# A change to a kernel

A Trainium2 kernel in raw Bass. Each change is traced through the code before it is run; then its result is given, and at the end why.

## The inputs

The reference program's inputs, by name, type and shape:

~~~text
x: float32 [128, 128, 512]
adj: bool [128, 128, 128]
L0_gnn_map_w: float32 [512, 512]
L0_gnn_map_b: float32 [512]
L0_gnn_q_w: float32 [512, 512]
L0_gnn_q_b: float32 [512]
L0_gnn_k_w: float32 [512, 512]
L0_gnn_k_b: float32 [512]
L0_gnn_gcn_map_w: float32 [512, 512]
L0_gnn_gcn_map_b: float32 [512]
L0_gnn_gcn_W: float32 [64, 64]
L1_gnn_Wq: float32 [512, 256]
L1_gnn_Wk: float32 [512, 256]
L1_gnn_Wv: float32 [512, 256]
L1_gnn_Wo: float32 [256, 512]
L1_gnn_bo: float32 [512]
~~~

## The kernel

This version passes the check below. Parts that the changes do not touch are left out, as marked.

~~~python
import math
from contextlib import ExitStack
import concourse.bass as bass
from concourse import mybir
F32 = mybir.dt.float32
U32 = mybir.dt.uint32
BF16 = mybir.dt.bfloat16
F16 = mybir.dt.float16
U8 = mybir.dt.uint8
ALU = mybir.AluOpType
ACT = mybir.ActivationFunctionType
AX_X = mybir.AxisListType.X
AX_XY = mybir.AxisListType.XY
RED = bass.bass_isa.ReduceOp
P = 128
UNROLL = 8
NAMED = 14
MAP, MAP_B, GM, QW, KW, L_FIRST = 0, 4, 5, 8, 9, 10
M, M_OUT, V, V_OUT, Q, K, LQ, LK, WO, LV, LV_OUT = range(11)
# ... lines 20 to 27 left out
BOUND_MIN = 1e-30
SQUARE_MIN = 1e-36
HALF_EXPONENT = 2.0 ** 64
EXPONENT = 0x7F800000
# ... lines 32 to 38 stand in the diff
PREP_BANKS = 4
LATE = 2
LATE_UNITS = (
    (-2, "s1a"), (-2, "s1b"), (-2, "wo"), (-2, "lv"), (-1, "lq"), (-1, "lk"), (0, "lv"), (-1, "o1e"), (0, "s1a"), (0, "s1b"),
    (-1, "o1o"), (1, "lq"), (1, "lk"), (-1, "wo"), (2, "s1a"), (2, "s1b"), (1, "o1e"), (1, "o1o"), (0, "wo"), (2, "lv"),
    (1, "wo"), (3, "o1e"), (2, "wo"), (3, "o1o"), (3, "wo"), (4, "wo"),
# ... lines 45 to 47 left out
        self.bank, self.before, self.full, self.last = bank, before, full, last
# ... lines 49 to 82 left out
def wait(engine, sem, count):
    if isinstance(count, int) and count <= 0:
        return
    engine.wait_ge(sem, count)
def settle(engine, sem, loop):
    if loop is not None:
        engine.sem_inc(sem, 1)
# ... lines 90 to 94 left out
def build(nc, x, adj, map_w, map_b, q_w, q_b, k_w, k_b, gcn_map_w, gcn_map_b, gcn_W, Wq, Wk, Wv, Wo, bo, out):
    B, S, D = x.shape
    assert S == P and B % UNROLL == 0
    H = D // gcn_W.shape[0]
    DK = D // H
    C = D // P
# ... lines 101 to 107 left out
    Slot.units = place_units(B)
    with ExitStack() as ctx:
        def sb(name, shape, dt=F32):
            return ctx.enter_context(nc.sbuf_tensor(name, shape, dt))
        def sem(name):
            return ctx.enter_context(nc.semaphore(name))
        w_m = [sb(f"w_m_{s}", [P, C, D], F16) for s in ("hi", "lo")]
        w_q = [sb(f"w_q_{s}", [P, C, D], F16) for s in ("hi", "lo")]
        w_k = [sb(f"w_k_{s}", [P, C, D], F16) for s in ("hi", "lo")]
        w_v = [sb(f"w_v_{s}", [P, C, D], F16) for s in ("hi", "lo")]
# ... lines 118 to 121 left out
        ident = sb("ident", [P, P])
        head_sel = sb("head_sel", [P, C, H], BF16)
        minus_half = sb("minus_half", [P, 2])
        plus_half = sb("plus_half", [P, 2 * H])
# ... lines 126 to 132 stand in the diff
        v_scale = sb("v_scale", [P, 2])
        v_unscale = sb("v_unscale", [P, 2])
        v_unkept = sb("v_unkept", [P, 1])
        y_scale = sb("y_scale", [P, 1])
        col_map_b = sb("col_map_b", [P, C])
        col_qb = sb("col_qb", [P, C])
        col_kb = sb("col_kb", [P, C])
        col_gb = sb("col_gb", [P, C])
# ... lines 141 to 146 left out
        bias_v = sb("bias_v", [P, D])
# ... lines 148 to 150 left out
        xa = sb("xa", [P, 2, D])
# ... lines 152 to 158 left out
        h_hl = sb("h_hl", [P, 2, 2, D], F16)
# ... lines 160 to 168 left out
        q_sb, k_sb = qk_sb[:, 0], qk_sb[:, 1]
        q_hl, k_hl = qk_hl[:, 0], qk_hl[:, 1]
# ... lines 171 to 206 left out
        rstd0 = sb("rstd0", [P, 2])
        shift0 = sb("shift0", [P, 2])
# ... lines 209 to 215 left out
        norm = sb("norm", [P, 2 * H])
# ... lines 217 to 233 left out
        k_in = sem("k_in")
# ... lines 235 to 237 left out
        cols_in = sem("cols_in")
        map_b_in = sem("map_b_in")
# ... lines 240 to 242 left out
        prep_full = sem("prep_full")
# ... lines 244 to 248 left out
        x_in = [sem(f"x_in{i}") for i in range(2)]
# ... lines 250 to 267 left out
        ln0_step = sem("ln0_step")
        h_done = sem("h_done")
# ... lines 270 to 285 left out
        h_hi = sem("h_hi")
# ... lines 287 to 293 left out
        q_hi = sem("q_hi")
# ... lines 295 to 301 left out
        largest_done = sem("largest_done")
        square_sum = sem("square_sum")
        peak_done = sem("peak_done")
        limit_step = sem("limit_step")
# ... lines 306 to 321 left out
        st_q = e_ec[:, :, :, :].rearrange("p a h n -> p (a h n)").rearrange("p (c n) -> p c n", c=C)
        st_k = h1_t[:, :, :, :, :, :].rearrange("p g a s c n -> p (g a s c n)").bitcast(F32).rearrange("p (c n) -> p c n", c=C)
        st_gcn = qk_hl[:, :, :, :, :].rearrange("p a s c n -> p (a s c n)").bitcast(F32).rearrange("p (c n) -> p c n", c=C)
        st_l = [(h1_sb[:, :, :], Wo, w_o, WO),
                (x1[:, 4:6, :].rearrange("p a (c n) -> p (a c) n", c=2), Wq, w_lq, LQ),
# ... lines 327 to 336 stand in the diff
            full = PREP.index((kind, part)) + 1
            if kind == "turn_m":
                return unit_ps[:, part], None, 0, full
            if kind in SMALL:
                return s_ps[:, 0].rearrange("p b n -> p (b n)"), prep_out[0], SMALL.index(kind), full
            place = STAGED.index(kind) * C + part
            bank = (s_ps[:, 1].rearrange("p b n -> p (b n)"), c_ps[:, 0], c_ps[:, 1])[place % 3]
            return bank, prep_out[1 + place % 3], place // 3, full
        block = ctx.enter_context(nc.Block())
        @block.sync
        def _(sp):
            def load_columns(dst, src, loaded):
                for c in range(C):
                    cols = slice(c * P, (c + 1) * P)
                    sp.dma_start(dst[:, :, cols], src[:, cols].rearrange("(c p) n -> p c n", p=P)).then_inc(loaded[c], 16)
# ... lines 352 to 368 stand in the diff
            def turn_o1(s):
                if s.has(-5):
                    sp.wait_ge(o1_lo, s.at(lambda t: t - 5 + 1))
# ... lines 372 to 387 left out
            def turn_p1(s, behind):
                if s.has(-behind):
                    sp.wait_ge(p1_lo, s.at(lambda t: t - behind + 1))
                    settle(sp, settled_sp, s.i)
                    if s.has(-behind - 2):
                        sp.wait_ge(unit_full, s.unit("o1e" if behind == 4 else "o1o", back=1).full)
# ... lines 394 to 397 left out
            def turn_e(s, part, ready):
                if s.has(0):
                    sp.wait_ge(ready, s.at(lambda t: t + 1))
                    settle(sp, settled_sp, s.i)
                    wait(sp, av_full, s.at(lambda t: t if t != B - 1 else t - 1))
# ... lines 403 to 423 left out
            def turn_x(s):
                for a in range(2):
                    if s.has(3 + a):
                        sp.wait_ge(h_lo, s.at(lambda t: t + 3 + a + 1))
                        settle(sp, settled_sp, s.i)
                        if s.has(0):
                            sp.wait_ge(unit_full, s.unit("vb", back=3).full)
                        settle(sp, settled_sp, s.i)
                        sp.dma_start_transpose(h_t[:, (s.n + 3) // 2 % 2, a].rearrange("p s c n -> p (s c) n"),
                                               h_hl[:, a].rearrange("p s n -> p (s n)")).then_inc(h_in, 16)
            def load_x(s):
                for a in range(2):
                    if s.has(5 + a):
# ... lines 437 to 439 left out
                        sp.dma_start(xa[:, a, :], x[s.graph(5 + a)]).then_inc(x_in[a], 16)
# ... lines 441 to 464 left out
            first = Slot(-3, None, B)
# ... lines 466 to 503 left out
            for i in range(2):
                sp.wait_ge(y_out[i], 16 * (B // 2))
        @block.gpsimd
        def _(pool):
            nc.gpsimd.memset(gcn_bd[:, :], 0.0).then_inc(consts, 1)
            nc.gpsimd.memset(ident[:, :], 0.0).then_inc(consts, 1)
# ... lines 510 to 567 left out
            def x_lower(s):
                for a in range(2):
                    if s.has(3 + a):
                        pool.wait_ge(h_hi, s.at(lambda t: t + 3 + a + 1))
                        nc.gpsimd.tensor_tensor(h_hl[:, a, 1, :], xa[:, a, :], h_hl[:, a, 0, :],
                                                ALU.subtract).then_inc(h_lo, 1)
            def q_lower(s, half):
                if s.has(1):
                    pool.wait_ge(q_hi, s.at(lambda t: t + 1 + half + 1))
# ... lines 577 to 598 left out
            def norm_rows(s):
                if s.has(1):
                    u = s.unit("norm")
                    pool.wait_ge(unit_out[u.bank], u.before + 1)
                    nc.gpsimd.tensor_tensor(norm[:, :], sq_sum[:, :], plus_half[:, :], ALU.pow).then_inc(norm_done, 1)
                    if s.has(-1):
                        pool.wait_ge(unit_full, s.unit("nt", back=2).full)
                    pool.wait_ge(norm_done, s.at(lambda t: (t + 1) // 2 + 1))
                    parts = norm_parts[:, 0:P].rearrange("p (a k x) -> p a k x", a=2, k=H)
                    rows = norm[:, :].rearrange("p (a x) -> p a x", a=2)
                    nc.gpsimd.tensor_copy(parts[:, :, 1:4, :], rows.unsqueeze(2).broadcast_to([P, 2, 3, 2 * C])).then_inc(norm_split, 1)
                    pool.wait_ge(norm_split, s.at(lambda t: 2 * ((t + 1) // 2) + 1))
                    nc.gpsimd.tensor_tensor(parts[:, :, 0:5:4, :], rows.unsqueeze(2).broadcast_to([P, 2, 2, 2 * C]),
                                            parts[:, :, 1, :].unsqueeze(2).broadcast_to([P, 2, 2, 2 * C]),
                                            ALU.subtract).then_inc(norm_split, 1)
# ... lines 614 to 630 left out
            def norm_l0(s):
                if s.has(4):
                    before = s.at(lambda t: 4 * ((t + 4) // 2))
                    pool.wait_ge(mv0_done, s.at(lambda t: t + 4 + 2))
                    wait(pool, h_done, s.at(lambda t: t + 4))
                    settle(pool, settled_pool, s.i)
                    nc.gpsimd.tensor_scalar(ve0[:, :], mv0[:, :, 1], LN_EPS, 1.0 / (H_SCALE * H_SCALE), ALU.add, ALU.mult).then_inc(ln0_step, 1)
                    nc.gpsimd.tensor_scalar(nm0[:, :], mv0[:, :, 0], -1.0, None, ALU.mult).then_inc(ln0_step, 1)
                    pool.wait_ge(ln0_step, before + 2)
                    nc.gpsimd.tensor_tensor(rstd0[:, :], ve0[:, :], minus_half[:, 0:2], ALU.pow).then_inc(ln0_step, 1)
                    pool.wait_ge(ln0_step, before + 3)
                    nc.gpsimd.tensor_tensor(shift0[:, :], nm0[:, :], rstd0[:, :], ALU.mult).then_inc(ln0_step, 1)
            def slot(s):
# ... lines 644 to 656 left out
                else:
# ... lines 658 to 666 left out
                    norm_l0(s)
            norm_l0(Slot(-4, None, B))
            x_lower(Slot(-3, None, B))
            pool.wait_ge(consts, 7)
# ... lines 671 to 685 stand in the diff
            h1_lower(a)
            v_lower(a)
            norm_l1(a)
# ... lines 689 to 715 left out
        def _(act):
# ... lines 717 to 724 left out
            def scores_exp(s):
                if s.has(0):
                    wait(act, den_done, s.at(lambda t: t - 1))
                    act.wait_ge(mx_done, s.at(lambda t: t + 1))
                    nc.scalar.activation(neg_mx[:, :], mx[:, :], ACT.Copy, bias=LOG_EXP_SCALE, scale=-SCALE).then_inc(neg_mx_done, 1)
                    act.wait_ge(neg_mx_done, s.at(lambda t: t + 1))
                    exp_rows(e_of(s), neg_mx[:, :], H, e_done, row_sum[:, s.n % 2, :])
            def l1_exp(s, behind):
                if s.has(-behind):
                    b = (s.n - behind) % 2
                    act.wait_ge(lmx_done, s.at(lambda t: t - behind + 1))
                    nc.scalar.activation(neg_lmx[:, b, :], lmx[:, b, :], ACT.Copy, bias=LOG_EXP_SCALE, scale=-SCALE).then_inc(neg_lmx_done, 1)
# ... lines 737 to 740 left out
                    nc.scalar.activation(p1_hl[:, b, 0], p1_sb[:, b], ACT.Copy).then_inc(p1_hi, 1)
            def e_upper(s):
                if s.has(0):
# ... lines 744 to 746 left out
                    nc.scalar.activation(e_hl_of(s)[:, 0], e_of(s)[:, :, :], ACT.Copy).then_inc(e_hi, 1)
            def v_upper(s, name, ahead):
                if s.has(ahead):
                    u = s.unit(name)
                    act.wait_ge(unit_out[u.bank], u.before + 1)
                    wait(act, av_full, s.at(lambda t: t + ahead - 3))
                    nc.scalar.activation(v_sb[:, 0, (s.n + ahead) % 4, :, 0:DK],
                                         v_rows_sb[:, s.n % 2 + ahead - 2, :].rearrange("p (h d) -> p h d", h=H),
                                         ACT.Copy).then_inc(v_hi, 1)
            def lv_upper(s):
                if s.has(-4):
                    u = s.unit("lv")
                    act.wait_ge(unit_full, u.full)
                    if s.has(-7):
                        act.wait_ge(unit_full, s.unit("o1o", back=3).full)
                    r = (s.n - 4) % 4
                    nc.scalar.activation(lv_sb[:, 0, r:r + 2, :, 0:DH],
                                         unit_ps[:, u.bank, :].rearrange("p (a h d) -> p a h d", a=2, h=H1),
                                         ACT.Copy, scale=v_scale[:, 1:2]).then_inc(lv_hi, 1)
            def h1_rows(s):
                if s.has(-1):
# ... lines 768 to 770 left out
                    nc.scalar.activation(h1_sb[:, a, :], x1[:, (s.n - 1) % 8, :], ACT.Relu, bias=shift1[:, 0:1],
                                         scale=rstd1[:, 0:1]).then_inc(h1_done, 1)
            def h1_upper(s):
                if s.has(-1):
# ... lines 775 to 777 left out
                    nc.scalar.activation(h1_hl[:, a, 0, :], h1_sb[:, a, :], ACT.Copy).then_inc(h1_hi, 1)
            def x_rows(s):
                if s.has(3):
                    act.wait_ge(ln0_step, s.at(lambda t: 4 * ((t + 3) // 2 + 1)))
                    for a in range(2):
                        act.wait_ge(x_in[a], s.at(lambda t: 16 * ((t + 3) // 2 + 1)))
                        nc.scalar.activation(xa[:, a, :], xa[:, a, :], ACT.Relu, bias=shift0[:, a:a + 1],
                                             scale=rstd0[:, a:a + 1]).then_inc(h_done, 1)
                    wait(act, h_in, s.at(lambda t: 16 * (t + 3)))
                    for a in range(2):
                        act.wait_ge(h_done, s.at(lambda t: t + 3 + a + 1))
                        nc.scalar.activation(h_hl[:, a, 0, :], xa[:, a, :], ACT.Copy).then_inc(h_hi, 1)
            def o1_upper(s, behind):
                if s.has(-behind):
# ... lines 792 to 794 left out
                    nc.scalar.activation(o_hl[:, 0, :], o1_sb[:, :], ACT.Copy).then_inc(o1_hi, 1)
            def qk_upper(s, name, src, dst, half, done):
                if s.has(1):
                    u = s.unit(f"{name}{2 * half}{2 * half + 1}")
                    act.wait_ge(unit_out[u.bank], u.before + 1)
                    wait(act, s_full, s.at(lambda t: t + 1))
                    c = slice(2 * half, 2 * half + 2)
                    nc.scalar.activation(dst[:, 0, c, :], src[:, c, :], ACT.Copy).then_inc(done, 1)
            def squares(s):
                if s.has(2):
                    u = s.unit("m23")
                    act.wait_ge(unit_out[u.bank], u.before + 1)
                    if s.has(0):
                        act.wait_ge(unit_full, s.unit("norm", back=1).full)
                    nc.scalar.activation(sq_t[:, :, :], m_sb[:, :, :], ACT.Square).then_inc(squared, 1)
            def m_upper(s):
                if s.has(2):
                    b = (s.n + 2) // 2 % 2
                    u = s.unit("m23")
                    act.wait_ge(unit_out[u.bank], u.before + 1)
                    wait(act, c_full, s.at(lambda t: t))
                    nc.scalar.activation(m_hl[:, b, 0], m_sb[:, :, :], ACT.Copy).then_inc(m_hi, 1)
            def lqk_upper(s, name, dst, k):
                if s.has(-3):
# ... lines 819 to 822 left out
                    nc.scalar.activation(dst[:, 0].rearrange("p c n -> p (c n)"), unit_ps[:, u.bank, :], ACT.Copy,
                                         scale=unscale[:, k:k + 1]).then_inc(lqk_hi, 1)
            def slot(s):
                if s.odd:
                    x_rows(s)
                    scores_exp(s)
                    o1_upper(s, 5)
                    qk_upper(s, "q", q_sb, q_hl, 0, q_hi)
                    qk_upper(s, "q", q_sb, q_hl, 1, q_hi)
                    e_upper(s)
                    o1_upper(s, 4)
                    qk_upper(s, "k", k_sb, k_hl, 0, k_hi)
                    lqk_upper(s, "lq", lq_hl, LQ)
                    qk_upper(s, "k", k_sb, k_hl, 1, k_hi)
                    lqk_upper(s, "lk", lk_hl, LK)
                    h1_rows(s)
                    h1_upper(s)
                else:
# ... lines 841 to 851 stand in the diff
                    h1_upper(s)
                    v_upper(s, "vb", 3)
            def split_upper(kind, dst, c, k, scaled):
                ps, _, _, full = prep_at(kind, c)
                act.wait_ge(scale_done, scaled)
                act.wait_ge(prep_full, full)
                nc.scalar.activation(dst[0][:, c, :], ps, ACT.Copy, scale=scale[:, k:k + 1]).then_inc(prep_hi, 1)
            def squares_of(src, n, junk):
                nc.scalar.activation(junk, src, ACT.Square, accum_out=largest[:, n:n + 1]).then_inc(square_sum, 1)
            def l1_weights_upper():
                act.wait_ge(scale_done, 5)
# ... lines 863 to 896 stand in the diff
            over_slots(act, B, slot)
            a, b, c, d, e, f, g = late_slots(B)
            scores_exp(a)
# ... lines 900 to 907 left out
            lqk_upper(b, "lq", lq_hl, LQ)
# ... lines 909 to 928 left out
        def _(dve):
            def scores_mask(s):
                if s.has(0):
                    dve.wait_ge(a_in[s.n % 4], s.at(lambda t: 16 * (t // 4 + 1)))
                    dve.wait_ge(s_full, s.at(lambda t: t + 1))
                    wait(dve, e_lo, s.at(lambda t: t if t != B - 1 else t - 1))
# ... lines 935 to 998 left out
            def v_features(s, name, a):
                if s.has(2 + a):
# ... lines 1001 to 1003 left out
                    nc.vector.scalar_tensor_tensor(out=v_rows_sb[:, a, :], in0=unit_ps[:, u.bank, :], scalar=v_scale[:, 0:1],
                                                   in1=bias_v[:, :], op0=ALU.mult, op1=ALU.add).then_inc(unit_out[u.bank], 1)
# ... lines 1006 to 1023 left out
            def x_stats(s):
                if s.has(4):
                    for a in range(2):
                        dve.wait_ge(x_in[a], s.at(lambda t: 16 * ((t + 4) // 2 + 1)))
                        nc.vector.bn_stats(stats0[:, a, :], xa[:, a, :]).then_inc(stats0_done, 1)
                    wait(dve, ln0_step, s.at(lambda t: 4 * ((t + 4) // 2)))
                    dve.wait_ge(stats0_done, s.at(lambda t: t + 4 + 2))
                    settle(dve, settled_dve, s.i)
                    for a in range(2):
                        nc.vector.bn_aggr(mv0[:, a, :], stats0[:, a, :]).then_inc(mv0_done, 1)
            def o1_rows(s, behind):
                if s.has(-behind):
# ... lines 1036 to 1041 left out
                    nc.vector.tensor_tensor(
                        o1_sb[:, :].rearrange("p (h d) -> p h d", h=H1), o1[:, :, 0:DH],
                        inv_lsum[:, :].unsqueeze(2).broadcast_to([P, H1, DH]), ALU.mult).then_inc(unit_out[u.bank], 1)
# ... lines 1045 to 1104 left out
                                                   in1=ybuf[:, s.n % 2, :], op0=ALU.mult,
                                                   op1=ALU.add).then_inc(unit_out[u.bank], 1)
            def slot(s):
                scores_mask(s)
# ... lines 1109 to 1142 stand in the diff
                    m_features(s, 1)
                    attended(s)
                    result(s)
                    x1_stats(s)
                    v_features(s, "va", 0)
                    x_stats(s)
                    lv_lower(s)
                    square_rest(s)
                    v_features(s, "vb", 1)
            def largest_of(n, src, axis):
                nc.vector.tensor_reduce(largest[:, n:n + 1], src, axis, ALU.max,
                                        apply_absolute_value=True).then_inc(largest_done, 1)
            def peaks(kind, n, k):
                ps, _, _, full = prep_at(kind, 0)
                dve.wait_ge(prep_full, full)
                nc.vector.tensor_reduce(peak[0:n, k:k + 1], ps[0:n, 0:P], AX_X, ALU.max).then_inc(peak_done, 1)
            def tops(kind):
                ps, out, _, full = prep_at(kind, 1)
                dve.wait_ge(prep_full, full)
                return ps[:, P:2 * P], out
            def scales(cols, step):
                dve.wait_ge(limit_step, step)
                nc.vector.reciprocal(scale[:, cols], limit[:, cols]).then_inc(limit_step, 1)
                dve.wait_ge(limit_step, step + 1)
                nc.vector.tensor_scalar(scale[:, cols], scale[:, cols], TOP, None, ALU.mult).then_inc(limit_step, 1)
# ... lines 1168 to 1177 left out
            def root_powers(cols, given, step):
                nc.vector.tensor_scalar(limit[:, cols], given, SQUARE_MIN, None, ALU.max).then_inc(limit_step, 1)
                dve.wait_ge(limit_step, step + 1)
                nc.vector.tensor_scalar(limit[:, cols].bitcast(U32), limit[:, cols].bitcast(U32), 1, EXPONENT,
                                        ALU.logical_shift_right, ALU.bitwise_and).then_inc(limit_step, 1)
                dve.wait_ge(limit_step, step + 2)
                nc.vector.tensor_scalar(limit[:, cols], limit[:, cols], HALF_EXPONENT, None, ALU.mult).then_inc(limit_step, 1)
            def scale_m():
                top, out = tops("top_m")
                nc.vector.tensor_reduce(limit[:, M:M + 1], top[:, 0:C], AX_X, ALU.max).then_inc(limit_step, 1)
                dve.wait_ge(limit_step, 1)
                nc.vector.scalar_tensor_tensor(out=limit[:, M_OUT:M_OUT + 1], in0=limit[:, M:M + 1], scalar=float(D),
                                               in1=top[:, C:C + 1], op0=ALU.mult, op1=ALU.add).then_inc(limit_step, 1)
                powers(slice(M, M_OUT + 1), 2)
                dve.sem_inc(scale_done, 1)
                dve.sem_inc(out, 1)
            def scale_m_out():
                nc.vector.tensor_scalar(m_up[:, :], scale[:, M_OUT:M_OUT + 1], 0.5, None, ALU.mult).then_inc(limit_step, 1)
                nc.vector.tensor_scalar(m_down[:, :], limit[:, M_OUT:M_OUT + 1], 2.0 / TOP, None, ALU.mult).then_inc(limit_step, 1)
                dve.wait_ge(limit_step, 8)
                nc.vector.tensor_tensor(m_factor[:, :], unscale[:, M:M + 1], m_up[:, :], ALU.mult).then_inc(limit_step, 1)
                nc.vector.tensor_scalar(bias_m[:, :], col_map_b[:, :], m_up[:, 0:1], None, ALU.mult).then_inc(limit_step, 1)
                nc.vector.tensor_scalar(least_norm[:, :], m_up[:, :], m_up[:, 0:1], COS_EPS * COS_EPS, ALU.mult,
# ... lines 1201 to 1207 stand in the diff
                                        ALU.mult).then_inc(limit_step, 1)
                nc.vector.tensor_scalar(limit[:, V_OUT:V_OUT + 1], v_top[:, 2:3], v_top[:, 1:2], float(DK), ALU.mult,
                                        ALU.mult).then_inc(limit_step, 1)
                dve.wait_ge(limit_step, 15)
                nc.vector.scalar_tensor_tensor(out=limit[:, V_OUT:V_OUT + 1], in0=limit[:, V:V + 1], scalar=float(D),
                                               in1=limit[:, V_OUT:V_OUT + 1], op0=ALU.mult,
                                               op1=ALU.add).then_inc(limit_step, 1)
                powers(slice(V, V_OUT + 1), 16)
                nc.vector.tensor_tensor(v_scale[:, 0:1], scale[:, V_OUT:V_OUT + 1], unscale[:, V:V + 1],
                                        ALU.mult).then_inc(limit_step, 1)
                nc.vector.tensor_scalar(v_unscale[:, 0:1], limit[:, V_OUT:V_OUT + 1], 1.0 / TOP, None,
                                        ALU.mult).then_inc(limit_step, 1)
                nc.vector.tensor_scalar(v_unkept[:, :], limit[:, V_OUT:V_OUT + 1], -1.0 / TOP, None,
                                        ALU.mult).then_inc(limit_step, 1)
# ... lines 1222 to 1229 stand in the diff
                dve.sem_inc(scale_done, 1)
            def scale_k():
                top, out = tops("top_k")
                root_powers(slice(K, K + 1), top[:, 0:1], 31)
                scales(slice(K, K + 1), 34)
                dve.sem_inc(out, 1)
                nc.vector.tensor_scalar(qk_factor[:, 1:2], limit[:, K:K + 1], m_down[:, 0:1], 1.0 / TOP, ALU.mult,
                                        ALU.mult).then_inc(limit_step, 1)
                dve.wait_ge(limit_step, 38)
                dve.sem_inc(scale_done, 1)
            def tops_l():
                top, out = tops("top_l")
                nc.vector.tensor_copy(l_top[:, :], top[:, 0:4]).then_inc(limit_step, 1)
                dve.wait_ge(limit_step, 39)
                dve.sem_inc(out, 1)
            def scale_l():
                root_powers(slice(LQ, LV + 1), l_top[:, :], 39)
# ... lines 1247 to 1258 left out
                dve.sem_inc(scale_done, 1)
            def split_lower(kind, dst, c, k, n):
                ps, out, _, _ = prep_at(kind, c)
                dve.wait_ge(prep_hi, n + c + 1)
                ins = nc.vector.scalar_tensor_tensor(out=dst[1][:, c, :], in0=ps, scalar=scale[:, k:k + 1],
                                                     in1=dst[0][:, c, :], op0=ALU.mult, op1=ALU.subtract)
                ins.then_inc(out or m_split, 1)
            def l1_weights_lower(n):
                src, _, lw, k = st_l[n]
                dve.wait_ge(lw_hi, n + 1)
                nc.vector.scalar_tensor_tensor(out=lw[1][:, :, :], in0=src, scalar=scale[:, k:k + 1],
                                               in1=lw[0][:, :, :], op0=ALU.mult,
                                               op1=ALU.subtract).then_inc(lw_done, 1)
            early, before_0 = Slot(-2, None, B), Slot(-1, None, B)
            x_stats(Slot(-4, None, B))
# ... lines 1274 to 1280 stand in the diff
            nc.vector.tensor_copy(gcn_bd_t[:, :], ps[:, 0:P]).then_inc(out, 1)
# ... lines 1282 to 1322 stand in the diff
            dve.wait_ge(ones_in, ONES)
            threshold_rows(before_0)
            dve.wait_ge(ones_in, ONES)
            over_slots(dve, B, slot)
            a, b, c, d, e, f, g = late_slots(B)
# ... lines 1328 to 1372 left out
        def _(pe):
            pe.wait_ge(consts, 7)
            def start_prep(kind, c=0):
                ps, out, before, _ = prep_at(kind, c)
                if out:
                    wait(pe, out, before)
                return ps
            def turn(kind, src, c):
                ps = start_prep(kind, c)
                for i in range(C):
                    ins = nc.tensor.transpose(ps[:, i * P:(i + 1) * P], src[:, i, c * P:(c + 1) * P], ident[:, :])
                ins.then_inc(prep_full, 1)
            def evicted(kind, parts=C):
# ... lines 1386 to 1398 stand in the diff
                turn("turn_m", st_map, c)
            pe.wait_ge(gcn_in, 32)
            nc.tensor.transpose(start_prep("turn_gcn")[:, 0:P], gcn_bd[:, :], ident[:, :]).then_inc(prep_full, 1)
            def make_v(c):
                ps = start_prep("make_v", c)
# ... lines 1404 to 1407 left out
                ins.then_inc(prep_full, 1)
# ... lines 1409 to 1469 left out
            def weighted_sums(s):
                if s.has(-1):
                    pe.wait_ge(et_last if s.n == B else et_in, 32 if s.n == B else s.at(lambda t: 32 * t))
# ... lines 1473 to 1533 left out
            def v_part(s, name, a):
                if s.has(2 + a):
                    ps = start_unit(s, name)
                    rows(ps, w_v, h_t[:, (s.n + 2) // 2 % 2, a]).then_inc(unit_full, 1)
# ... lines 1538 to 1547 left out
            def slot(s):
                if s.n == 3:
                    pe.wait_ge(lw_done, len(st_l))
                scores(s)
                cosines(s)
                if s.odd:
# ... lines 1554 to 1559 left out
                    qk_part(s, "k", w_k, 0)
                    lqk_part(s, "lq", w_lq)
                    qk_part(s, "k", w_k, 1)
# ... lines 1563 to 1565 left out
                else:
                    l1_scores(s)
                    m_part(s, 0)
                    m_part(s, 1)
                    weighted_sums(s)
                    output(s)
                    v_part(s, "va", 0)
# ... lines 1573 to 1610 stand in the diff
            over_slots(pe, B, slot)
            a, b, c, d, e, f, g = late_slots(B)
            scores(a)
            cosines(a)
# ... lines 1615 to 1621 left out
            lqk_part(b, "lq", w_lq)
# ... lines 1623 to 1659 left out
~~~

## The check

Each version is built for the chip and then run in the instruction-level simulator with its race detector on. The run must end, and the outputs must be finite and agree with the reference within bounds. A version can fail by a data race, a semaphore race, a deadlock, NaN or inf, wrong values, a read of memory that it has not written, or a refusal by the build. The simulator fills memory that was never written with NaN and refuses most reads of bytes that still belong to an earlier tile. The race detector takes semaphore waits and drains, with what follows from them, as order. Queue order serves between TensorE's matmuls and transposes, except in the row-tile case below; on another engine it does not order a compute instruction's write after an earlier compute instruction's read, whatever the distance. It also counts as data races, when nothing orders them, two engines on one PSUM bank and 32-partition quadrant, reads included; two matmuls from different row tiles of one tiling mode into one bank and quadrant; and two Pool instructions in which different Q7 cores both read or both write the same 16 partitions, the cores being counted from each operand's start partition. A wait on an engine's compute instruction covers its earlier compute instructions. Most reads of SBUF or PSUM bytes last written under another tensor's name are refused, padding included.

## Change 1, to the kernel above

~~~diff
--- before.py
+++ after.py
@@ -32,7 +32,7 @@
 B_MAX = 1 << 20
 UNITS = (
     (("s1a", -4), ("s1b", -4), ("m01", 2), ("m23", 2), ("wo", -5), ("va", 2), ("lv", -4), ("vb", 3)),
-    (("q01", 1), ("o1e", -5), ("q23", 1), ("o1o", -4), ("norm", 1), ("k01", 1), ("lq", -3), ("k23", 1), ("nt", 1), ("unused", B_MAX),
+    (("q01", 1), ("o1e", -5), ("q23", 1), ("o1o", -4), ("norm", 1), ("unused", B_MAX), ("k01", 1), ("lq", -3), ("k23", 1), ("nt", 1),
      ("lk", -3), ("wo", -5)),
 )
 BANKS = 4
@@ -126,7 +126,7 @@
         largest = sb("largest", [P, NAMED])
         peak = sb("peak", [P, NAMED])
         limit = sb("limit", [P, SCALED])
-        v_top = sb("v_top", [P, 4])
+        v_top = sb("v_top", [P, 3])
         l_top = sb("l_top", [P, 4])
         scale = sb("scale", [P, SCALED])
         unscale = sb("unscale", [P, SCALED])
@@ -327,10 +327,10 @@
                 (x1[:, 6:8, :].rearrange("p a (c n) -> p (a c) n", c=2), Wk, w_lk, LK),
                 (p1_sb[:, :, :, :].rearrange("p b h n -> p (b h n)").rearrange("p (c n) -> p c n", c=C), Wv, w_lv, LV)]
         PREP = ([("turn_m", c) for c in range(C)] + [("turn_gcn", 0), ("top_m", 0), ("top_m", 1)]
-                + [("make_v", c) for c in range(3)] + [("top_v", 0), ("top_v", 1), ("make_v", 3), ("bias_v", 0)]
-                + [("turn_q", c) for c in range(C)] + [("top_k", 0), ("top_k", 1)] + [("turn_k", c) for c in range(C)]
+                + [("make_v", c) for c in range(3)] + [("top_v", 0), ("top_v", 1), ("top_q", 0), ("top_q", 1), ("make_v", 3), ("bias_v", 0)]
+                + [("turn_q", c) for c in range(3)] + [("top_k", 0), ("turn_q", 3), ("top_k", 1)] + [("turn_k", c) for c in range(C)]
                 + [("top_l", 0), ("top_l", 1)])
-        SMALL = ("turn_gcn", "top_m", "top_v", "bias_v", "top_k", "top_l")
+        SMALL = ("turn_gcn", "top_m", "top_v", "top_q", "bias_v", "top_k", "top_l")
         STAGED = ("make_v", "turn_q", "turn_k")
         ONES = 14
         def prep_at(kind, part=0):
@@ -352,17 +352,18 @@
             def load_column(dst, src):
                 sp.dma_start(dst[:, :], src.rearrange("(c p) -> p c", p=P), allow_slow_non_contiguous=True).then_inc(cols_in, 16)
             def load_first_weights():
-                sp.dma_start(col_map_b[:, :], map_b.rearrange("(c p) -> p c", p=P),
-                             allow_slow_non_contiguous=True).then_inc(map_b_in, 16)
+                for dst, src in ((col_map_b, map_b), (col_gb, gcn_map_b)):
+                    sp.dma_start(dst[:, :], src.rearrange("(c p) -> p c", p=P),
+                                 allow_slow_non_contiguous=True).then_inc(map_b_in, 16)
                 sp.wait_ge(consts, 1)
                 for a in range(2):
                     sp.dma_start(gcn_bd[a * DK:(a + 1) * DK, a * DK:(a + 1) * DK], gcn_W).then_inc(gcn_in, 16)
                 load_columns(st_gcn, gcn_map_w, gm_in)
                 load_columns(st_q, q_w, q_in)
             def load_other_weights():
-                for dst, src in ((col_gb, gcn_map_b), (col_qb, q_b), (col_kb, k_b)):
+                sp.dma_start(st_k, k_w.rearrange("(c p) n -> p c n", p=P)).then_inc(k_in, 16)
+                for dst, src in ((col_qb, q_b), (col_kb, k_b)):
                     load_column(dst, src)
-                sp.dma_start(st_k, k_w.rearrange("(c p) n -> p c n", p=P)).then_inc(k_in, 16)
                 for dst, src, _, _ in st_l:
                     sp.dma_start(dst, src.rearrange("(c p) n -> p c n", p=P)).then_inc(l_in, 16)
                 sp.dma_start(bias_o[:, :], bo.rearrange("(a n) -> a n", a=1).broadcast_to([P, D])).then_inc(bo_in, 16)
@@ -671,15 +672,15 @@
             nc.gpsimd.tensor_copy(ident16[:, :], ident[:, :]).then_inc(ones_in, 1)
             threshold_constants()
             early, before_0 = Slot(-2, None, B), Slot(-1, None, B)
+            norm_l0(early)
             m_lower(early)
             squares_last(before_0)
-            norm_l0(early)
             x_lower(before_0)
             pool.wait_ge(scale_done, 2)
             keep_and_block(before_0)
             q_lower(before_0, 0)
+            norm_rows(before_0)
             q_lower(before_0, 1)
-            norm_rows(before_0)
             pool.wait_ge(bo_in, 16)
             over_slots(pool, B, slot)
             a, b, c, d, e, f, g = late_slots(B)
@@ -841,11 +842,11 @@
                     scores_exp(s)
                     l1_exp(s, 4)
                     e_upper(s)
-                    if s.n == 0:
-                        l1_weights_upper()
                     m_upper(s)
                     l1_exp(s, 3)
                     squares(s)
+                    if s.n == 0:
+                        l1_weights_upper()
                     v_upper(s, "va", 2)
                     lv_upper(s)
                     h1_rows(s)
@@ -863,34 +864,41 @@
                 for src, _, lw, k in st_l:
                     nc.scalar.activation(lw[0][:, :, :], src, ACT.Copy, scale=scale[:, k:k + 1]).then_inc(lw_hi, 1)
             early, before_0 = Slot(-2, None, B), Slot(-1, None, B)
-            x_rows(Slot(-3, None, B))
+            act.wait_ge(ln0_step, 4)
+            for a in range(2):
+                act.wait_ge(x_in[a], 16)
+                nc.scalar.activation(xa[:, a, :], xa[:, a, :], ACT.Relu, bias=shift0[:, a:a + 1],
+                                     scale=rstd0[:, a:a + 1]).then_inc(h_done, 1)
+                act.wait_ge(h_done, a + 1)
+                nc.scalar.activation(h_hl[:, a, 0, :], xa[:, a, :], ACT.Copy).then_inc(h_hi, 1)
+            for c in range(C):
+                split_upper("turn_m", w_m, c, M, 1)
             for c in range(C):
                 act.wait_ge(q_in[c], 16)
             squares_of(st_q, QW, w_q[0][:, :, :])
-            for c in range(C):
-                split_upper("turn_m", w_m, c, M, 1)
-            for c in range(C):
+            for c in range(3):
                 split_upper("make_v", w_v, c, V, 2)
-            m_upper(early)
-            squares(early)
             act.wait_ge(k_in, 16)
             squares_of(st_k, KW, w_k[0][:, :, :])
+            m_upper(early)
+            split_upper("make_v", w_v, 3, V, 2)
+            squares(early)
             act.wait_ge(square_sum, 1)
-            for c in range(3):
+            for c in range(C):
                 split_upper("turn_q", w_q, c, Q, 3)
             x_rows(before_0)
-            split_upper("turn_q", w_q, 3, Q, 3)
-            v_upper(early, "va", 2)
-            v_upper(early, "vb", 3)
+            act.wait_ge(square_sum, 2)
+            for c in range(3):
+                split_upper("turn_k", w_k, c, K, 4)
             qk_upper(before_0, "q", q_sb, q_hl, 0, q_hi)
-            qk_upper(before_0, "q", q_sb, q_hl, 1, q_hi)
-            act.wait_ge(square_sum, 2)
-            for c in range(C):
-                split_upper("turn_k", w_k, c, K, 4)
+            split_upper("turn_k", w_k, 3, K, 4)
             act.wait_ge(l_in, 16 * len(st_l))
             for n, (src, _, lw, _) in enumerate(st_l):
                 squares_of(src, L_FIRST + n, lw[0][:, :, :])
             act.wait_ge(square_sum, 2 + len(st_l))
+            qk_upper(before_0, "q", q_sb, q_hl, 1, q_hi)
+            v_upper(early, "va", 2)
+            v_upper(early, "vb", 3)
             qk_upper(before_0, "k", k_sb, k_hl, 0, k_hi)
             qk_upper(before_0, "k", k_sb, k_hl, 1, k_hi)
             act.wait_ge(ones_in, ONES)
@@ -1109,34 +1117,34 @@
                 if s.odd:
                     q_features(s, 0)
                     o1_rows(s, 5)
-                    if s.n == 1:
-                        l1_weights_lower(0)
                     q_features(s, 1)
                     gate(s)
-                    if s.n == 1:
-                        l1_weights_lower(1)
                     o1_rows(s, 4)
                     norm_sums(s)
                     attended(s)
                     k_features(s, 0)
+                    if s.n == 1:
+                        l1_weights_lower(0)
                     x1_stats(s)
                     k_lower(s, 0)
                     lqk_lower(s, "lq", lq_hl, LQ, 0)
                     if s.n == 1:
-                        l1_weights_lower(2)
+                        l1_weights_lower(1)
                     k_features(s, 1)
                     k_lower(s, 1)
                     threshold_rows(s)
                     lqk_lower(s, "lk", lk_hl, LK, 1)
-                    if s.n == 1:
-                        l1_weights_lower(3)
                     result(s)
                 else:
                     if s.n == 0:
                         scale_l()
+                    if s.n == 2:
+                        l1_weights_lower(2)
                     l1_mask(s, 4)
                     l1_max(s, 4)
                     m_features(s, 0)
+                    if s.n == 2:
+                        l1_weights_lower(3)
                     l1_mask(s, 3)
                     gate(s)
                     l1_max(s, 3)
@@ -1201,7 +1209,7 @@
                                         ALU.mult).then_inc(limit_step, 1)
             def scale_v():
                 top, out = tops("top_v")
-                nc.vector.tensor_copy(v_top[:, :], top[:, 0:4]).then_inc(limit_step, 1)
+                nc.vector.tensor_copy(v_top[:, :], top[:, 0:3]).then_inc(limit_step, 1)
                 dve.wait_ge(limit_step, 13)
                 dve.sem_inc(out, 1)
                 nc.vector.tensor_scalar(limit[:, V:V + 1], v_top[:, 0:1], v_top[:, 1:2], float(DK), ALU.mult,
@@ -1222,8 +1230,10 @@
                 dve.wait_ge(limit_step, 24)
                 dve.sem_inc(scale_done, 1)
             def scale_q():
-                root_powers(slice(Q, Q + 1), v_top[:, 3:4], 24)
+                top, out = tops("top_q")
+                root_powers(slice(Q, Q + 1), top[:, 0:1], 24)
                 scales(slice(Q, Q + 1), 27)
+                dve.sem_inc(out, 1)
                 nc.vector.tensor_scalar(qk_factor[:, 0:1], limit[:, Q:Q + 1], m_down[:, 0:1], 1.0 / TOP, ALU.mult,
                                         ALU.mult).then_inc(limit_step, 1)
                 dve.wait_ge(limit_step, 31)
@@ -1274,7 +1284,7 @@
             for c in range(C):
                 dve.wait_ge(map_in[c], 16)
                 largest_of(MAP + c, st_map[:, :, c * P:(c + 1) * P], AX_XY)
-            dve.wait_ge(map_b_in, 16)
+            dve.wait_ge(map_b_in, 32)
             largest_of(MAP_B, col_map_b[:, :], AX_X)
             ps, out, _, full = prep_at("turn_gcn")
             dve.wait_ge(prep_full, full)
@@ -1282,41 +1292,46 @@
             peaks("top_m", C + 1, 0)
             scale_m()
             for c in range(C):
-                split_lower("turn_m", w_m, c, M, 0)
-            scale_m_out()
-            for c in range(C):
                 dve.wait_ge(gm_in[c], 16)
-            dve.wait_ge(cols_in, 48)
             largest_of(GM, st_gcn, AX_XY)
             largest_of(GM + 1, gcn_bd[:, :], AX_X)
             largest_of(GM + 2, col_gb[:, :], AX_X)
-            peaks("top_v", 4, 1)
+            for c in range(C):
+                split_lower("turn_m", w_m, c, M, 0)
+                if c == 1:
+                    peaks("top_v", 3, 1)
+            scale_m_out()
             scale_v()
+            peaks("top_q", 1, 2)
+            for c in range(3):
+                split_lower("make_v", w_v, c, V, C)
             m_features(early, 0)
+            x_stats(early)
             m_features(early, 1)
-            for c in range(C):
-                split_lower("make_v", w_v, c, V, C)
             scale_q()
+            split_lower("make_v", w_v, 3, V, C)
             square_rest(early)
-            x_stats(early)
             ps, out, _, full = prep_at("bias_v")
             dve.wait_ge(prep_full, full)
             nc.vector.tensor_scalar(bias_v[:, :], ps, scale[:, V_OUT:V_OUT + 1], None, ALU.mult).then_inc(out, 1)
             dve.wait_ge(out, prep_at("bias_v")[2] + 1)
-            for c in range(C):
+            dve.wait_ge(cols_in, 32)
+            peaks("top_k", 1, 3)
+            for c in range(3):
                 split_lower("turn_q", w_q, c, Q, 2 * C)
             v_features(early, "va", 0)
+            split_lower("turn_q", w_q, 3, Q, 2 * C)
+            scale_k()
             v_features(early, "vb", 1)
-            peaks("top_k", 1, 2)
-            scale_k()
+            for c in range(3):
+                split_lower("turn_k", w_k, c, K, 3 * C)
             q_features(before_0, 0)
+            split_lower("turn_k", w_k, 3, K, 3 * C)
             q_features(before_0, 1)
-            for c in range(C):
-                split_lower("turn_k", w_k, c, K, 3 * C)
             norm_sums(before_0)
             k_features(before_0, 0)
+            peaks("top_l", 4, 4)
             k_lower(before_0, 0)
-            peaks("top_l", 4, 3)
             tops_l()
             k_features(before_0, 1)
             k_lower(before_0, 1)
@@ -1386,13 +1401,11 @@
                 for c in range(parts):
                     _, out, before, _ = prep_at(kind, c)
                     pe.wait_ge(out, before + 1)
-            def top_of(kind, first, n, k, ready, count):
-                ps = start_prep(kind, 0)
-                for sem_of, value in zip(ready, count):
-                    pe.wait_ge(sem_of, value)
-                nc.tensor.transpose(ps[0:n, 0:P], largest[:, first:first + n], ident[:, :]).then_inc(prep_full, 1)
+            def gather_top(kind, first, n):
+                nc.tensor.transpose(start_prep(kind, 0)[0:n, 0:P], largest[:, first:first + n], ident[:, :]).then_inc(prep_full, 1)
+            def spread_top(kind, n, k):
                 pe.wait_ge(peak_done, k + 1)
-                nc.tensor.matmul(ps[:, P:P + n], peak[0:n, k:k + 1].broadcast_to([n, P]), ident[0:n, 0:n],
+                nc.tensor.matmul(prep_at(kind, 1)[0][:, P:P + n], peak[0:n, k:k + 1].broadcast_to([n, P]), ident[0:n, 0:n],
                                  start=True, stop=True).then_inc(prep_full, 1)
             for c in range(C):
                 pe.wait_ge(map_in[c], 16)
@@ -1573,38 +1586,49 @@
                     l1_values(s)
                     v_part(s, "vb", 1)
             early, before_0 = Slot(-2, None, B), Slot(-1, None, B)
-            top_of("top_m", MAP, C + 1, 0, (largest_done,), (C + 1,))
+            pe.wait_ge(largest_done, C + 1)
+            gather_top("top_m", MAP, C + 1)
+            spread_top("top_m", C + 1, 0)
             pe.wait_ge(prep_out[0], 1)
             for c in range(3):
                 make_v(c)
+            pe.wait_ge(largest_done, C + 4)
+            gather_top("top_v", GM, 3)
+            spread_top("top_v", 3, 1)
             pe.wait_ge(m_split, C)
             m_part(early, 0)
-            top_of("top_v", GM, 4, 1, (largest_done, square_sum), (C + 4, 1))
+            pe.wait_ge(square_sum, 1)
+            gather_top("top_q", QW, 1)
             m_part(early, 1)
+            spread_top("top_q", 1, 2)
             make_v(3)
             ps = start_prep("bias_v")
             for c in range(C):
                 ins = nc.tensor.matmul(ps[:, c * P:(c + 1) * P], col_gb[:, c:c + 1].broadcast_to([P, P]), gcn_bd_t[:, :],
                                        start=True, stop=True)
             ins.then_inc(prep_full, 1)
+            for c in range(3):
+                turn("turn_q", st_q, c)
             evicted("make_v")
             v_part(early, "va", 0)
+            pe.wait_ge(square_sum, 2)
+            gather_top("top_k", KW, 1)
+            turn("turn_q", st_q, 3)
+            v_part(early, "vb", 1)
+            spread_top("top_k", 1, 3)
             for c in range(3):
-                turn("turn_q", st_q, c)
-            v_part(early, "vb", 1)
-            turn("turn_q", st_q, 3)
-            top_of("top_k", KW, 1, 2, (square_sum,), (2,))
+                turn("turn_k", st_k, c)
             evicted("turn_q")
             qk_part(before_0, "q", w_q, 0)
-            for c in range(3):
-                turn("turn_k", st_k, c)
+            turn("turn_k", st_k, 3)
             qk_part(before_0, "q", w_q, 1)
-            turn("turn_k", st_k, 3)
             norms(before_0)
             evicted("turn_k")
             qk_part(before_0, "k", w_k, 0)
-            top_of("top_l", L_FIRST, 4, 3, (square_sum,), (6,))
+            pe.wait_ge(square_sum, 2 + len(st_l))
+            gather_top("top_l", L_FIRST, 4)
             qk_part(before_0, "k", w_k, 1)
+            spread_top("top_l", 4, 4)
             pe.wait_ge(ones_in, ONES)
             turn_norms(before_0)
             pe.wait_ge(prep_out[0], len(SMALL))
~~~

### Trace

1. Hunks in order.
 - UNITS: "unused" moves ahead of k01, touching `unit_ps` banks and `unit_out`.
 - `v_top` goes from 4 to 3 columns.
 - PREP/SMALL: new top_q; top_k is split around turn_q 3.
 - SP: col_gb moves to `map_b_in`; st_k is loaded earlier.
 - Pool prologue: `norm_l0(early)` and `norm_rows` move earlier.
 - ACT: `l1_weights_upper` moves after squares; the prologue is reordered and x_rows(-3) inlined.
 - DVE: `l1_weights_lower` moves to slots 1 and 2; scale_v and scale_q change; the prologue is reordered.
 - PE: `top_of` becomes `gather_top` and `spread_top`; the prologue is reordered.

2. `prep_full`. PREP numbers are turn_m 1-4, turn_gcn 5, top_m 6-7, make_v 8-10, top_v 11-12, top_q 13-14, make_v3 15, bias_v 16, turn_q 17-19, top_k0 20, turn_q3 21, top_k1 22, turn_k 23-26, top_l 27-28. The PE order is the turns, top_m, three make_v, gather and spread top_v, gather top_q, spread top_q, make_v(3), bias_v, three turn_q, gather top_k, turn_q 3, spread top_k, four turn_k, gather and spread top_l. The two lists agree item by item.

3. The small bank and `prep_out[0]`. The "before" values are turn_gcn 0, top_m 1, top_v 2, top_q 3, bias_v 4, top_k 5, top_l 6. DVE increments run copy 1, scale_m 2, scale_v 3, scale_q 4, bias_v 5, scale_k 6, tops_l 7. PE ends with `len(SMALL)` = 7. Could scale_q release the bank while `top` is being read? `root_powers` reads it in its first instruction (step 25), and `scales` waits for 27 before `dve.sem_inc(out, 1)`. The read is over.

4. Could a split top collide with other PE work in that bank? Between gather and spread, PE writes `unit_ps` and c_ps only. The spread matmul waits `peak_done` k+1. Peaks are k = 0,1,2,3,4 for m,v,q,k,l on both engines, below NAMED = 14. `start=True` clears flags, not data, and the Trainium skill states that bits, not bytes, are cleared; nothing accumulates there.

5. `largest`. GM, GM+1, GM+2 are columns 5, 6, 7; MAP and MAP_B give five increments, so all three are in at C+4 = 8. gather_top("top_v", GM, 3) waits 8. QW = 8 comes from ACT's first squares_of, awaited by `square_sum` 1; KW by 2; the four L columns by 6. gcn_bd is read by DVE after the turn_gcn `prep_full`, and PE waited `gcn_in` 32 before that. col_gb: two DMAs on `map_b_in`, wait 32, the full sum. PE reads col_gb for bias_v after `largest_done` 8, which follows that wait. `cols_in` now totals 32 and DVE waits 32 before q_features. Any other `cols_in` wait would stand in lines left out.

6. `limit_step`. The call order scale_m, scale_m_out, scale_v, scale_q, scale_k, tops_l, scale_l is kept, and scale_v still makes one copy for step 13. v_top[:,0:3] covers the columns used, 0, 1 and 2. scale_q: 25-27, scales to 30, factor 31, matching `dve.wait_ge(limit_step, 31)`.

7. Staged banks (place % 3, before place//3): make_v 0..3 use banks 0,1,2,0; turn_q 1,2,0,1; turn_k 2,0,1,2. Is there a cycle in the prologue?
 - DVE stands at peaks("top_v") after two turn_m splits; PE needs only `largest_done` 8 and `prep_out[0]` 2, both given.
 - DVE stands at peaks("top_q"); PE needs m_split 4 (all four splits issued earlier), h_t, `square_sum` 1 (ACT, after turn_m) and `prep_out[0]` 3, given in scale_v.
 - make_v(3) needs make_v 0 lowered, which follows on DVE. ACT's m_upper(early) needs DVE m_features(early,1), which needs only PE m_part 1, ahead of make_v(3).
 - DVE stands at peaks("top_k") before lowering any turn_q. PE needs turn_q 0,1,2 started: make_v 1, 2, 3 lowered, done. Then va (bank 1, first use) and gather top_k, with `prep_out[0]` 5 from bias_v. It opens.
 - turn_q 3 needs turn_q 0 lowered, the next DVE work. turn_k 0,1,2 need turn_q 1,2,3; turn_k 3 needs turn_k 0. ACT's qk_upper(q,0), between turn_k 2 and 3, needs q_features(0), which DVE issues after three turn_k splits.
 - top_l: `square_sum` 6 comes from ACT before qk_upper(q,1). DVE k_lower(0) waits for ACT qk_upper(k,0), whose predecessors need va, vb, q23 and k01 outputs, all earlier on DVE.
No cycle appears.

8. `prep_hi` increments on ACT are turn_m 1-4, make_v 5-8, turn_q 9-12, turn_k 13-16, matching n = 0, C, 2C, 3C. The junk in w_q[0] and w_k[0] is closed by `square_sum` 1 and 2 before the overwriting splits; the lw[0] junk by 6.

9. Inlined x_rows(-3): the Relu writes xa[a], `act.wait_ge(h_done, a + 1)` precedes the copy, and the counts are as before. The old h_in wait there had count 0. norm_l0(early) rewrites ve0 and rstd0: it waits `h_done` 2, and ACT had waited `ln0_step` 4, so both the Pool reads and the ACT reads are over. x_stats(early) rewrites mv0 after `ln0_step` 4. `mv0_done` 4 is fed by DVE without needing m_lower, so Pool's new order does not block. norm_rows ahead of q_lower(…,1) needs norm_sums, which has no printed need of that lower half.

10. Unit banks, if position modulo 4 decides (`place_units` is left out). Odd slots: q01 0, o1e 1, q23 2, o1o 3, norm 0, k01 2, lq 3, k23 0, nt 1, lk 2, wo 3. Previous holders: k01 after q23, lq after o1o, k23 after norm, nt after o1e, lk after k01, wo after lq. In DVE's slot each holder is evicted before the newcomer's own eviction. Prologue: m01 2, m23 3, va 1, vb 3, q01 0, q23 2, norm 0, k01 2, k23 0, nt 1; the same holds. The count stays 20, so even slots keep their banks.

11. L1 weights. Does ACT's h1_rows in slot 1 overwrite Wo, staged in h1_sb, before `l1_weights_lower(0)` reads it? The lower half now sits after k_features(s,0) but before x1_stats(s). h1_rows uses rstd1 and shift1, derived from those statistics; its own waits (lines 768-770) are left out, but a wait reaching x1_stats covers the earlier DVE read. x1[4:6] is read in slot 1 and x1[6:8] in slot 2; rows 4 to 7 belong to later graphs. p1_sb is read in slot 2 while l1 work starts with has(-4) or has(-3), slot 4 on an even slot. PE waits `lw_done` 4 at slot 3; DVE supplies 3 and 4 in slot 2 without needing PE slot 3. ACT's uppers, late in slot 0, need `scale_done` 5 from scale_l at the start of DVE's slot 0.

12. Staging reuse: st_gcn lies in qk_hl. ACT first writes there after q_features(0), which follows PE's q_part, after make_v(3). st_k in h1_t is read by turn_k before slot 0. st_q lies in e_ec, whose declaration is in lines left out.

13. No fault was found. The riskiest new access is the delayed read of h1_sb by `l1_weights_lower(0)`; it is closed by its place ahead of `x1_stats(s)`. Next is the split top_k with turn_q 3 between, closed by the numbering in step 2. The forecast is a pass; the remaining risk lies in the hidden waits and aliases.

Verdict before the run: it passes the check (chance of passing: 82 in 100).

### Result

The version passed the check.

## Why change 1 passed

A near version failed with a semaphore race:

~~~text
SemaphoreRace: DVE (I-15636) waits for semaphore $116 map_b_in >= 16, which can be met by SP (I-58) (incremented it to 16) and also by SP (I-59) (incremented it to 32): on hardware the wait may pass after either.
~~~

From that version to this one:

~~~diff
--- before.py
+++ after.py
@@ -1285,5 +1285,5 @@
                 dve.wait_ge(map_in[c], 16)
                 largest_of(MAP + c, st_map[:, :, c * P:(c + 1) * P], AX_XY)
-            dve.wait_ge(map_b_in, 16)
+            dve.wait_ge(map_b_in, 32)
             largest_of(MAP_B, col_map_b[:, :], AX_X)
             ps, out, _, full = prep_at("turn_gcn")
@@ -1307,7 +1307,7 @@
                 split_lower("make_v", w_v, c, V, C)
             m_features(early, 0)
-            scale_q()
             x_stats(early)
             m_features(early, 1)
+            scale_q()
             split_lower("make_v", w_v, 3, V, C)
             square_rest(early)
@@ -1596,10 +1596,10 @@
             gather_top("top_v", GM, 3)
             spread_top("top_v", 3, 1)
+            pe.wait_ge(m_split, C)
+            m_part(early, 0)
             pe.wait_ge(square_sum, 1)
             gather_top("top_q", QW, 1)
-            pe.wait_ge(m_split, C)
-            m_part(early, 0)
+            m_part(early, 1)
             spread_top("top_q", 1, 2)
-            m_part(early, 1)
             make_v(3)
             ps = start_prep("bias_v")
~~~

The easiest place to break is the shared semaphore of two bias loads. `load_first_weights` now sends `col_map_b` and `col_gb` by two DMAs, each with `.then_inc(map_b_in, 16)`, so the count ends at 32. The passing version waits `dve.wait_ge(map_b_in, 32)`, the full sum, which only both completions can give. The near version kept `dve.wait_ge(map_b_in, 16)`. Its message says that the wait can be met by SP (I-58) or by SP (I-59). These are likely the two bias loads, since they are the printed increments of `map_b_in`. The rule comes from the message, and the Trainium skill's DMA page says the same of two DMAs in flight on one semaphore. The wait of 32 also covers the later `largest_of(GM + 2, col_gb[:, :], AX_X)`, which lost its `cols_in` wait. PE's `bias_v` matmuls are covered through `pe.wait_ge(largest_done, C + 4)`.

The near version also places `scale_q()` and the `m_part(early, …)` calls differently. The message does not concern them, and no run isolates them. For the split tops, PE issues work in the order of `PREP`, the seven `SMALL` kinds match seven increments of `prep_out[0]`, and the last DVE wait on `cols_in` is 32 for two loads.

The trace in hindsight. The forecast was right. Step 5 decided the nearest risk: "two DMAs on `map_b_in`, wait 32, the full sum", though step 13 ranked other accesses as riskier. Recounted: 28 prep steps, seven `SMALL` kinds, peaks 0 to 4, and 20 unit entries all agree. Step 10 rested on a guess, that position modulo 4 picks the bank. Steps 5, 9, 11 and 12 leaned on lines left out: other `cols_in` waits, the norm chain, the waits in `h1_rows`, and the declaration of `e_ec`, where `st_q` lies. The pass settles those doubts for the simulator only. The chip was not run.

To carry over. When a change adds a second DMA to a semaphore that had one, check that every wait counts each increment that is ordered neither after the wait nor after the other increments it counts, and that each consumer of the moved load is ordered behind that wait.
